# A change to a kernel

A Trainium2 kernel in raw Bass. Each change is traced through the code before it is run; then its result is given, and at the end why.

## The inputs

From the reference program:

~~~python
kernel_name = 'mk_vit_tower_cls_d4_tok_img1024_r4_e944b1'
~~~

The reference program's inputs, by name, type and shape:

~~~text
x: float32 [8, 256, 256, 1]
cls_tok: float32 [1, 1, 256]
L0_tok_Wa: float32 [1024, 1]
L0_tok_ba: float32 [1]
L0_tok_Wd1: float32 [3072, 3]
L0_tok_bd1: float32 [3]
L0_tok_Wd2: float32 [12288, 3]
L0_tok_bd2: float32 [3]
L0_tok_Wd3: float32 [49152, 3]
L0_tok_bd3: float32 [3]
L0_attn_Wk: float32 [64, 256]
L0_attn_Wv: float32 [64, 256]
L0_attn_Wq: float32 [64, 256]
L0_attn_Wg: float32 [1, 256]
L0_attn_bg: float32 [1]
L0_attn_Wo: float32 [256, 64]
L0_ffn_norm_scale: float32 [256]
L0_ffn_w_router: float32 [8, 256]
L0_ffn_w_up: float32 [8, 1024, 256]
L0_ffn_w_down: float32 [8, 256, 512]
L1_attn_Wq_down: float32 [256, 1024]
L1_attn_Wk_down: float32 [256, 1024]
L1_attn_Wv_down: float32 [256, 1024]
L1_attn_Wq_up_c: float32 [64, 8]
L1_attn_Wq_up_e: float32 [64, 8]
L1_attn_Wk_up_c: float32 [64, 8]
L1_attn_Wk_up_e: float32 [64, 8]
L1_attn_Wv_up: float32 [64, 16]
L1_attn_Wc: float32 [256, 256]
L1_ffn_w_router: float32 [16, 256]
L1_ffn_gate_up_proj: float32 [16, 256, 1024]
L1_ffn_down_proj: float32 [16, 512, 256]
L1_ffn_w_gate: float32 [512, 256]
L1_ffn_w_up: float32 [512, 256]
L1_ffn_w_down: float32 [256, 512]
L2_attn_Win_f: float32 [1024, 256]
L2_attn_convw_f: float32 [512, 4]
L2_attn_convb_f: float32 [512]
L2_attn_Wx_f: float32 [80, 512]
L2_attn_Wdt_f: float32 [512, 16]
L2_attn_bdt_f: float32 [512]
L2_attn_Alog_f: float32 [512, 32]
L2_attn_Dp_f: float32 [512]
L2_attn_Wout_f: float32 [256, 512]
L2_attn_ln_g_f: float32 [256]
L2_attn_ln_b_f: float32 [256]
L2_attn_Win_b: float32 [1024, 256]
L2_attn_convw_b: float32 [512, 4]
L2_attn_convb_b: float32 [512]
L2_attn_Wx_b: float32 [80, 512]
L2_attn_Wdt_b: float32 [512, 16]
L2_attn_bdt_b: float32 [512]
L2_attn_Alog_b: float32 [512, 32]
L2_attn_Dp_b: float32 [512]
L2_attn_Wout_b: float32 [256, 512]
L2_attn_ln_g_b: float32 [256]
L2_attn_ln_b_b: float32 [256]
L2_attn_Wfuse: float32 [256, 512]
L2_attn_bfuse: float32 [256]
L2_ffn_gate_w: float32 [8, 256]
L2_ffn_down_w: float32 [8, 64, 256]
L2_ffn_down_b: float32 [8, 64]
L2_ffn_up_w: float32 [8, 256, 64]
L2_ffn_up_b: float32 [8, 256]
L3_attn_W_Q: float32 [256, 256]
L3_attn_W_K: float32 [256, 256]
L3_attn_W_V: float32 [256, 256]
L3_attn_W_K_prime: float32 [256, 256]
L3_attn_W_O: float32 [256, 256]
L3_attn_alpha: float32 []
L3_ffn_router_w: float32 [32, 256]
L3_ffn_router_b: float32 [32]
L3_ffn_weights1: float32 [32, 256, 64]
L3_ffn_bias1: float32 [32, 64]
L3_ffn_weights2: float32 [32, 64, 256]
L3_ffn_bias2: float32 [32, 256]
~~~

## The kernel

This version passes the check below. Parts that the changes do not touch are left out, as marked.

~~~python
from contextlib import ExitStack
import numpy as np
import concourse.bass as bass
from concourse import mybir
F32 = mybir.dt.float32
BF16 = mybir.dt.bfloat16
U32 = mybir.dt.uint32
ALU = mybir.AluOpType
ACT = mybir.ActivationFunctionType
AX = mybir.AxisListType.X
P = 128
B = 8
D = 256
C = D // P
IMG = 256
T = IMG + 1
TP = 3 * P
BANK = 512
# ... lines 19 to 24 left out
def signal(nc, ctx, name):
    return ctx.enter_context(nc.semaphore(name))
# ... lines 27 to 43 left out
    k.sems = ExitStack()
    k.dve_link, k.act_link, k.pool_link, k.ln_free, k.ln_mean, k.ln_var, k.ln_sqd, k.ln_cent, k.ln_std, k.ln_log, k.ffn_out = k.shared = [
        signal(nc, k.sems, name + "_" + n) for n in SHARED]
def close_section(k, sems):
    if k.old is not None:
        k.old.close()
    k.old, k.stale = k.sems, [*sems, *k.shared]
# ... lines 51 to 75 left out
def section_tokens(nc, k, img, wa, wd, tok_b):
    rows = [IMG >> l for l in range(4)]
    cols = [8 >> l for l in range(4)]
    BB = 2
    G = 32
    open_section(nc, k, "tokens")
    with ExitStack() as ctx:
        sb = lambda name, shape: ctx.enter_context(nc.sbuf_tensor("tok_" + name, shape, F32))
# ... lines 84 to 216 left out
def layer_norm(nc, k, block, first=0):
    sq, rstd, ps = [k.ln_sq, k.ln_cen], k.ln_rstd, k.ln_ps
    def tensor(pe, use=None):
        def mean(i):
# ... lines 221 to 278 left out
def section_memory(nc, k, wqv, wk, wg, bg, wo):
    M = 64
# ... lines 281 to 284 left out
    with ExitStack() as ctx:
        sb = lambda name, shape: ctx.enter_context(nc.sbuf_tensor("mem_" + name, shape, F32))
        ps = lambda name, shape: ctx.enter_context(nc.psum_tensor("mem_" + name, shape, F32))
# ... lines 288 to 469 left out
U = B * G
RING, NB, NE = 3, 6, 4
# ... lines 472 to 510 left out
def section_attention(nc, k, tag, causal, scale, con, w_q, w_k, w_v, w_o, fold=None, rope=None, w_k2=None, alpha=None, normed=0):
    A = 2 if w_k2 is not None else 1
    QS = 2 if rope else 1
# ... lines 514 to 516 left out
    with ExitStack() as ctx:
        sb = lambda name, shape, dt=F32: ctx.enter_context(nc.sbuf_tensor(tag + "_" + name, shape, dt))
        ps = lambda name, shape: ctx.enter_context(nc.psum_tensor(tag + "_" + name, shape, F32))
        wq, wk = sb("wq", [P, QS, C, G * P]), sb("wk", [P, A, C, G * P])
# ... lines 521 to 529 left out
        pl = sb("pl", [HEADS, 2, A, 256])
# ... lines 531 to 546 left out
        free = [signal(nc, k.sems, tag + "_free%d" % n) for n in range(RING)]
# ... lines 548 to 563 left out
        with nc.Block() as block:
# ... lines 565 to 624 left out
            def _(pe):
# ... lines 626 to 672 left out
                def scores(u, a, jp):
                    row, col = 0 <= u + 1 < U, 0 <= u < U
# ... lines 675 to 727 left out
                def values(u, a):
                    i, g = u // G, u % G
                    ua = u * A + a
                    if ua >= 2:
                        pe.wait_ge(s["os_in"], ua - 1)
                    dst = po[:, ua % 2]
                    if A == 2:
                        read_out(pe, "lk", u)
                        pe.wait_ge(s["vl_in"], i + 1)
                        nc.tensor.matmul(dst[:, 0:256], vlb[:, i % 2, g].rearrange("p j w -> p (j w)"), pl[:, u % 2, a, :], start=True, stop=False)
                    read_out(pe, "v", i)
                    read_out(pe, "s2", u, a, 1)
                    read_out(pe, "s2", u, a, 0)
                    for t in range(2):
                        for jp in (1, 0):
                            e = (ua * 2 + 1 - jp) % NE
                            for o in range(2):
                                j = 2 * jp + o
                                q0 = t * P if causal else 0
                                ins = nc.tensor.matmul(dst[32 * j:32 * j + 32, q0:256], va[:, i % 2, t, g * J4 + j, :], ex[:, e, o, t * 256:t * 256 + 256 - q0],
                                                       start=(A == 1 and t == 0), stop=(t == 1))
                    ins.then_inc(s["av_done"], 1)
# ... lines 750 to 819 left out
            def _(act):
# ... lines 821 to 851 left out
                def invert(u):
                    done(act, "d", u)
                    if u >= 2:
                        act.wait_ge(s["og_in"], u - 1)
                    r = rc[:, u % 2].rearrange("p a t -> p (a t)")
                    nc.scalar.activation(r, bank("d", u)[:, 0, 0:A * 256], ACT.Ln).then_inc(s["log_in"], 1)
                    act.wait_ge(s["log_in"], u + 1)
                    released(nc.scalar.activation(r, r, ACT.Exp, scale=-1.0), "d", u)
# ... lines 860 to 1035 left out
def section_mamba(nc, k, con, dirs, bfuse, normed=0):
# ... lines 1037 to 1039 left out
    with ExitStack() as ctx:
        sb = lambda name, shape, dt=F32: ctx.enter_context(nc.sbuf_tensor("ssm_" + name, shape, dt))
        ps = lambda name, shape: ctx.enter_context(nc.psum_tensor("ssm_" + name, shape, F32))
# ... lines 1043 to 1065 left out
        py = ps("py", [P, 2, BANK])
# ... lines 1067 to 1073 left out
        SUB = 4 * NCH
# ... lines 1075 to 1091 left out
            def link(ins):
                n[0] += 1
                assert n[0] <= per
                ins.then_inc(sem, 1)
                eng.wait_ge(sem, u * per + n[0])
            return link
        with nc.Block() as block:
# ... lines 1099 to 1152 left out
                    def link(ins, w):
                        n[0] += w
                        ins.then_inc(s["soft_link"], w)
                        pool.wait_ge(s["soft_link"], u * 3 * DJ + n[0])
# ... lines 1157 to 1383 left out
            def _(act):
# ... lines 1385 to 1464 left out
                def body(u, v, d, before, after):
                    for n in range(NCH):
# ... lines 1467 to 1476 left out
                        for m in range(4):
                            free = Turn(u, SUB, 4)(4 * (n - 1) + m + 1) if n or before is not None else None
# ... lines 1479 to 1540 left out
            def _(dve):
# ... lines 1542 to 1551 left out
                nc.vector.tensor_tensor(w_out[:], w_out[:], w_mid[:].unsqueeze(3).broadcast_to([P, 2, DJ, D]), ALU.subtract).then_inc(s["w_ready"], 1)
# ... lines 1553 to 1563 left out
                def out_last(u):
                    dve.wait_ge(s["sum_l"], u + 1)
                    nc.vector.tensor_reduce(y_l[:, 0, :], t_l[:], AX, ALU.add).then_inc(s["y_last"], 1)
                def scale(u):
                    dve.wait_ge(s["std"], u + 1)
                    nc.vector.tensor_tensor(k.ln_cen[:], k.ln_cen[:], pm[:, 1, 0:T].unsqueeze(1).broadcast_to([P, C, T]), ALU.mult).then_inc(s["scaled"], 1)
# ... lines 1570 to 1578 left out
                def product(u, v, p):
# ... lines 1580 to 1584 left out
                    nc.vector.tensor_tensor(b2, b2, dtu2[:, v, j:j + 1, 0:L].broadcast_to([P, 2, L]), ALU.mult).then_inc(s["b_set"], 1)
# ... lines 1586 to 1620 left out
def section_adapters(nc, k, w_g, w_d, b_d, w_u, b_u):
    E, BN = 8, 64
    HC = E * BN // P
    open_section(nc, k, "adapters")
    with ExitStack() as ctx:
        sb = lambda name, shape, dt=F32: ctx.enter_context(nc.sbuf_tensor("ada_" + name, shape, dt))
        ps = lambda name, shape: ctx.enter_context(nc.psum_tensor("ada_" + name, shape, F32))
        wg, wd, wu = sb("wg", [P, C, E]), sb("wd", [P, C, E * BN]), sb("wu", [P, HC, D])
        bd, bu = sb("bd", [P, HC]), sb("bu", [P, C, E])
        iota = sb("iota", [P, E])
# ... lines 1631 to 1639 left out
        pl = ps("pl", [P, BANK])
        ph = ps("ph", [P, 2, 2, BANK])
        py = k.ln_ps
        s = {n: signal(nc, k.sems, "ada_" + n) for n in "w_in pooled logits sm_in sm_out diag_set spread gates_set h_done h_act h_scaled y_done y_out".split()}
        ln_tensor, ln_scalar, ln_vector = layer_norm(nc, k, None)
        with nc.Block() as block:
# ... lines 1646 to 1651 left out
            def _(pe):
# ... lines 1653 to 1677 left out
                nc.tensor.matmul(pl[:, 0:B * E], k.ones[0:B, 0:P], diag[:].rearrange("p b e -> p (b e)"), start=True, stop=True).then_inc(s["spread"], 1)
# ... lines 1679 to 1699 left out
            def _(dve):
# ... lines 1701 to 1705 left out
                def scale(i):
# ... lines 1707 to 1719 left out
                nc.vector.tensor_scalar(lg[:], pl[0:B, 0:E], st[:, 0:1], None, ALU.subtract).then_inc(s["sm_in"], 1)
# ... lines 1721 to 1736 left out
                nc.vector.tensor_tensor(diag[:], wt[:].unsqueeze(1).broadcast_to([B, B, E]), k.ident[0:B, 0:B].unsqueeze(2).broadcast_to([B, B, E]), ALU.mult).then_inc(s["diag_set"], 1)
# ... lines 1738 to 1753 left out
NTOK = B * T
NCK = -(-NTOK // P)
def chunk_width(m):
    return min(P, NTOK - m * P)
NTOK = B * T
NCK = -(-NTOK // P)
def chunk_width(m):
    return min(P, NTOK - m * P)
def section_sparse(nc, k, tag, E, top, w_router, w_up, w_down, b_router=None, scale=None, shared=False, ahead=0):
    K = 2 if top == "softmax2" else 1
    rms = top == "softmax2"
    glu = top != "one"
# ... lines 1766 to 1772 stand in the diff
    with ExitStack() as ctx:
# ... lines 1774 to 1784 stand in the diff
        hotb = sb("hotb", [P, E, NCK], BF16)
        mx, st, gt = sb("mx", [P, 2, NCK]), sb("st", [P, NCK]), sb("gt", [P, 3, NCK])
# ... lines 1787 to 1793 stand in the diff
        tok = sb("tok", [P, NCK, 2 * E + D])
        rstd = sb("rstd", [P, 2, 1 + rms, T])
        if rms:
            xn, eps2 = sb("xn", [P, 2, C, T]), sb("eps2", [P, 1])
        xr, xt = sb("xr", [P, XR, D]), sb("xt", [P, 2, C, P])
        if glu:
            up, down = sb("up", [P, WR, C, 2 * HID]), sb("down", [P, WR, J, D])
            act_g, hid, ht = sb("actg", [P, HID]), sb("hid", [P, 2, HID]), sb("ht", [P, J, P])
# ... lines 1802 to 1823 stand in the diff
        chunks_of = [[m for m in range(NCK) if (m * P + chunk_width(m) - 1) // T == i] for i in range(B)]
        n_r = 3 + (1 if rms else 0) + (1 if top == "one" else 0)
        flat = lambda ap: ap.rearrange("p c b t -> p c (b t)")
        xf, hf = flat(k.x[:]), flat(k.h[:])
        per_chunk = lambda ap: ap.unsqueeze(2).broadcast_to([P, NCK, E])
        per_expert = lambda ap: ap.unsqueeze(1).broadcast_to([P, NCK, E])
        turned_view = lambda ap: ap.rearrange("p e m -> p m e")
# ... lines 1831 to 1836 stand in the diff
            return pu[:, 0, v, 0:EH * NCK] if EH < E else pz[:, 1, 0:E * NCK]
        with nc.Block() as block:
            @block.sync
            def _(sp):
                sp.dma_start(w_r[:], w_router).then_inc(s["r_in"], 16)
                sp.dma_start(iota[:], k.iota.partition_broadcast(P)).then_inc(s["r_in"], 16)
                sp.dma_start(tri_f[:], k.tri).then_inc(s["r_in"], 16)
                if rms:
                    sp.dma_start(sc[:], scale).then_inc(s["r_in"], 16)
                if top == "one":
                    sp.dma_start(rb[:], b_router.partition_broadcast(P)).then_inc(s["r_in"], 16)
# ... lines 1848 to 1855 stand in the diff
                    if b >= WR:
                        sp.wait_ge(s["y_ps"], b - WR + 1)
                    if shared and b == WR - 1:
                        sp.wait_ge(s["sh_out"], B)
                    e = sp.value_load(eb[0:1, b:b + 1], min_val=0, max_val=E - 1)
                    if glu:
                        sp.dma_start(up[:, v], w_up[bass.ds(e, 1)].rearrange("o p c f -> p (o c) f")).then_inc(wsem[v], 16)
# ... lines 1863 to 1903 stand in the diff
                    if i >= 2:
                        pe.wait_ge(s["cent"], i - 1)
                    for c in range(C):
                        ins = nc.tensor.matmul(pu[:, i % 2, 0, 0:T], k.mean[:], k.h[:, c, i % B, :], start=(c == 0), stop=(c == C - 1))
                    ins.then_inc(s["mean"], 1)
                def variance(i):
                    pe.wait_ge(s["sqd"], i + 1)
                    if i >= 2:
                        pe.wait_ge(s["log"], i - 1)
                    for c in range(C):
                        ins = nc.tensor.matmul(pu[:, i % 2, 1, 0:T], k.mean[:], sq[i % 2][:, c, :], start=(c == 0), stop=(c == C - 1))
                    ins.then_inc(s["var"], 1)
                def turn_and_route(i):
                    if i == 0:
                        pe.wait_ge(s["rw_set"], 1)
                    for m in chunks_of[i]:
                        w = chunk_width(m)
                        at = slice(m * P, m * P + w)
                        pe.wait_ge(s["free"], i + 1)
                        if m >= 2:
                            pe.wait_ge(s["tok_out"], m - 1)
                        for c in range(C):
                            ins = nc.tensor.matmul(pl[0:w, m % 2, c * (E + P):(c + 1) * (E + P)], xf[:, c, at], rw[:, c, :], start=True, stop=True)
                        ins.then_inc(s["turned"], 1)
# ... lines 1928 to 1959 left out
                if shared:
                    pe.wait_ge(s["s_in"], 32)
                    pe.wait_ge(s["tok_out"], NCK)
                    for i in range(2):
                        shared_image(i)
                pe.wait_ge(s["hot_in"], 1)
                for v, (lo, hi) in enumerate(halves):
                    h2 = hotb[:, lo:hi, :].rearrange("p e m -> p (e m)")
# ... lines 1968 to 1977 stand in the diff
                    pe.wait_ge(xsem[b % XR], 16 * (b // XR + 1))
                    if b >= XB:
                        pe.wait_ge(s["xt_in"], b - XB + 1)
                    for c in range(C):
                        ins = nc.tensor.transpose(px(b)[:, c * P:c * P + P], xr[:, b % XR, c * P:c * P + P], k.ident[:])
                    ins.then_inc(s["xt_ps"], 1)
                def widen(b, g):
                    if g or not glu:
                        pe.wait_ge(s["xt_in"], b + 1)
                        pe.wait_ge(wsem[b % WR], (32 if glu else 16) * (b // WR + 1))
                        if b >= 2:
                            pe.wait_ge(s["hid_in"], b - 1)
# ... lines 1990 to 1994 left out
                    ins.then_inc(s["up_done"], 1)
                def turn_hidden(b):
                    pe.wait_ge(s["hid_in"], b + 1)
                    if b:
                        pe.wait_ge(s["ht_in"], b)
                    for j in range(J):
                        ins = nc.tensor.transpose(pz[:, 0, j * P:j * P + P], hid[:, b % 2, j * P:j * P + P], k.ident[:])
                    ins.then_inc(s["ht_ps"], 1)
                def narrow(b):
                    pe.wait_ge(s["ht_in"] if glu else s["hid_in"], b + 1)
                    if b:
                        pe.wait_ge(s["y_in"], b)
# ... lines 2007 to 2011 left out
                    ins.then_inc(s["y_ps"], 1)
                for b in range(XB):
                    turn_rows(b)
                for b in range(NBLK + 1):
                    if b < NBLK:
                        widen(b, 1)
                    if glu:
                        if b:
                            turn_hidden(b - 1)
                        if b < NBLK:
                            widen(b, 0)
                    if b + XB < NBLK:
                        turn_rows(b + XB)
                    if b:
                        narrow(b - 1)
# ... lines 2027 to 2043 stand in the diff
                    if m - 3 in ends:
                        variance(B + ends[m - 3])
            @block.scalar
            def _(act):
                act.preload_act_table_set("natural_log_exp_and_others")
                def square(i):
                    act.wait_ge(s["cent"], i + 1)
                    if i >= 2:
                        act.wait_ge(s["var"], i - 1)
                    nc.scalar.activation(sq[i % 2][:], k.x[:, :, i % B, :], ACT.Square).then_inc(s["sqd"], 1)
                def root(i):
                    act.wait_ge(s["var"], i + 1)
                    if i >= 2:
                        act.wait_ge(s["free"], i - 1)
                    if rms and i < B:
                        nc.scalar.activation(rstd[:, i % 2, 1], pu[:, i % 2, 1, 0:T], ACT.Ln, bias=eps2[:, 0:1], scale=1.0 + 1e-6)
                    nc.scalar.activation(rstd[:, i % 2, 0], pu[:, i % 2, 1, 0:T], ACT.Ln, bias=k.eps[:, 0:1]).then_inc(s["log"], 1)
                    act.wait_ge(s["log"], i + 1)
                    r = rstd[:, i % 2] if i < B else rstd[:, i % 2, 0]
                    nc.scalar.activation(r, r, ACT.Exp, scale=-0.5).then_inc(s["std"], 1)
                def take_tokens(i):
                    for m in chunks_of[i]:
                        w = chunk_width(m)
                        act.wait_ge(s["turned"], m + 1)
                        nc.scalar.copy(tok[0:w, m, :], pl[0:w, m % 2, 0:2 * E + D]).then_inc(s["tok_out"], 1)
# ... lines 2069 to 2077 left out
                if glu:
                    act.wait_ge(s["gate_in"], 1)
                    nc.scalar.activation(gt[:, 2, :], gt[:, 2, :], ACT.Exp).then_inc(s["exp_in"], 1)
                if top == "sigmoid1":
                    act.wait_ge(s["gate_set"], 1)
                    act.wait_ge(s["tok_out"], NCK)
                    for m in range(NCK):
                        w = chunk_width(m)
                        nc.scalar.activation(tok[0:w, m, rows], tok[0:w, m, rows], ACT.Copy, scale=gt[0:w, 0, m:m + 1]).then_inc(s["tok_set"], 1)
# ... lines 2087 to 2092 stand in the diff
                        if n >= 2:
                            act.wait_ge(s["sh_hid"], n - 1)
                        nc.scalar.activation(sg[:, n % 2, :], pu[:, n % 2, 1, 0:T], ACT.Silu).then_inc(s["sh_act"], 1)
                def take_rows(b):
                    act.wait_ge(s["xt_ps"], b + 1)
                    if b >= 2:
                        act.wait_ge(s["up_done"], 2 * (b - 1))
                    nc.scalar.copy(xt[:, b % 2].rearrange("p c t -> p (c t)"), px(b)[:, 0:D]).then_inc(s["xt_in"], 1)
                def activate(b):
                    if glu:
                        act.wait_ge(s["up_done"], 2 * b + 1)
                        if b:
                            act.wait_ge(s["hid_in"], b)
                        nc.scalar.activation(act_g[:], pu[:, b % 2, 1, :], ACT.Silu).then_inc(s["g_act"], 1)
                    else:
                        act.wait_ge(s["up_done"], b + 1)
                        if b >= 2:
                            act.wait_ge(s["y_ps"], b - 1)
                        nc.scalar.activation(ht[0:64, b % 2, :], pu[0:64, b % 2, 0, 0:P], ACT.Relu, bias=wt[0:64, b % WR, 128 + D:129 + D]).then_inc(s["hid_in"], 1)
                def take_result(b):
                    act.wait_ge(s["y_ps"], b + 1)
# ... lines 2114 to 2121 stand in the diff
                    if b < NBLK:
                        activate(b)
                    if glu and b + 1 < NBLK:
                        take_rows(b + 1)
                    if b:
                        take_result(b - 1)
                if ahead:
                    act.preload_act_table_set("natural_log_exp_and_others")
                for i in range(ahead + 1):
                    if i < ahead:
                        square(B + i)
                    if i:
                        root(B + i - 1)
# ... lines 2135 to 2141 stand in the diff
                link(nc.vector.memset(lg[:, NCK - 1, :], 0.0))
                nc.vector.memset(keep[:, :, 0:1], 0.0)
                nc.vector.memset(valid[:, NCK - 1:NCK], 0.0)
                if not glu:
# ... lines 2146 to 2148 left out
                def center(i):
                    dve.wait_ge(s["mean"], i + 1)
                    nc.vector.tensor_tensor(k.x[:, :, i % B, :], k.h[:, :, i % B, :], pu[:, i % 2, 0, 0:T].unsqueeze(1).broadcast_to([P, C, T]), ALU.subtract).then_inc(s["cent"], 1)
                def normalize(i):
                    dve.wait_ge(s["std"], i + 1)
                    xb = k.x[:, :, i % B, :]
                    by = lambda g: rstd[:, i % 2, g].unsqueeze(1).broadcast_to([P, C, T])
                    if rms and i < B:
                        if i >= 2:
                            dve.wait_ge(s["skipped"], i - 1)
                        nc.vector.tensor_tensor(xn[:, i % 2], xb, by(0), ALU.mult).then_inc(s["xn_set"], 1)
                        dve.wait_ge(s["xn_set"], i + 1)
# ... lines 2161 to 2164 left out
                    ins.then_inc(s["free"], 1)
                center(0)
                center(1)
                dve.wait_ge(s["r_in"], 16 * n_r)
                nc.vector.tensor_copy(tri[:], tri_f[:])
# ... lines 2170 to 2175 stand in the diff
                ins.then_inc(s["rw_set"], 1)
                for i in range(B):
                    if 0 < i < B - 1:
                        center(i + 1)
                    normalize(i)
                dve.wait_ge(s["tok_out"], NCK)
                wl = chunk_width(NCK - 1)
                for part in ((slice(0, P), slice(0, NCK - 1)), (slice(0, wl), slice(NCK - 1, NCK))):
# ... lines 2184 to 2195 left out
                if K == 2:
                    nc.vector.tensor_tensor(gt[:, 2, :], mx[:, 1, :], mx[:, 0, :], ALU.subtract).then_inc(s["gate_in"], 1)
                    link(nc.vector.tensor_tensor(wk[:], hot[:, 0], hot[:, 1], ALU.add))
                    nc.vector.tensor_tensor(turned_view(hotb[:]), wk[:], per_chunk(valid[:]), ALU.mult).then_inc(s["hot_in"], 1)
                else:
                    if glu:
                        nc.vector.tensor_scalar(gt[:, 2, :], mx[:, 0, :], -1.0, None, ALU.mult).then_inc(s["gate_in"], 1)
                    nc.vector.tensor_tensor(turned_view(hotb[:]), hot[:, 0], per_chunk(valid[:]), ALU.mult).then_inc(s["hot_in"], 1)
                if glu:
                    dve.wait_ge(s["exp_in"], 1)
                    link(nc.vector.tensor_scalar(gt[:, 0, :], gt[:, 2, :], 1.0, None, ALU.add))
# ... lines 2207 to 2215 stand in the diff
                def shared_add(i):
                    dve.wait_ge(s["sh_out"], i + 1)
                    nc.vector.tensor_tensor(k.h[:, :, i, :], k.h[:, :, i, :], pl[:, :, 0:T], ALU.add).then_inc(s["sh_add"], 1)
# ... lines 2219 to 2225 left out
                dve.wait_ge(s["ranked"], 1)
# ... lines 2227 to 2233 left out
                link(nc.vector.tensor_reduce(eb_f[:], ebc[:], AX, ALU.add))
                link(nc.vector.tensor_scalar(eb[:], eb_f[:], float(E - 1), None, ALU.min))
                link(nc.vector.tensor_tensor(nb[:], binc[:], nb[:], ALU.subtract))
                for v, (lo, hi) in enumerate(halves):
                    grid = lambda ap: ap.rearrange("p (e m) -> p e m", m=NCK)
                    link(nc.vector.tensor_tensor(pos[:, lo:hi, :], inc[:, lo:hi, :], grid(total_ps(v)), ALU.subtract))
                    link(nc.vector.tensor_tensor(pos[:, lo:hi, :], pos[:, lo:hi, :], grid(rank_ps(v)), ALU.add))
# ... lines 2241 to 2251 stand in the diff
                    if b >= 2:
                        dve.wait_ge(s["ht_ps"], b - 1)
                    nc.vector.tensor_tensor(hid[:, b % 2, :], pu[:, b % 2, 0, :], act_g[:], ALU.mult).then_inc(s["hid_in"], 1)
                def take_hidden(b):
                    dve.wait_ge(s["ht_ps"], b + 1)
                    if b:
                        dve.wait_ge(s["y_ps"], b)
                    nc.vector.tensor_copy(ht[:].rearrange("p j t -> p (j t)"), pz[:, 0, :]).then_inc(s["ht_in"], 1)
                def take_rows(b):
                    dve.wait_ge(s["xt_ps"], b + 1)
                    if b >= 2:
                        dve.wait_ge(s["up_done"], b - 1)
                    nc.vector.tensor_copy(xt[:, b % 2].rearrange("p c t -> p (c t)"), px(b)[:, 0:D]).then_inc(s["xt_in"], 1)
# ... lines 2265 to 2267 left out
                if glu:
                    for b in range(NBLK + 1):
                        if b:
                            take_hidden(b - 1)
                        if b < NBLK:
                            multiply(b)
                if rms:
# ... lines 2275 to 2290 stand in the diff
                    if m - 1 in ends:
                        center(B + ends[m - 1])
                    if m - 4 in ends:
                        normalize(B + ends[m - 4])
# ... lines 2295 to 2301 stand in the diff
        k = Kit()
        k.const_set, k.loads, k.stored, k.passed = [signal(nc, ctx, name) for name in ("const_set", "loads", "stored", "passed")]
        k.old, k.stale = None, []
# ... lines 2305 to 2309 left out
        k.mean = sb("mean", [P, P])
        k.ident = sb("ident", [P, P])
# ... lines 2312 to 2315 left out
        k.iota, k.tri, k.ctx = a["iota"], a["tri"], ctx
# ... lines 2317 to 2347 left out
def kmajor(w):
    K, M = w.shape
    return np.ascontiguousarray(w.reshape(K // P, P, M).transpose(1, 0, 2))
def kmajors(w):
    E, K, M = w.shape
    return np.ascontiguousarray(w.reshape(E, K // P, P, M).transpose(0, 2, 1, 3))
def pad_rows(w):
    M = w.shape[1]
    q = w.reshape(G, J4, DH, M)
    return np.concatenate([q, np.zeros_like(q)], axis=2).reshape(G, P, M).transpose(1, 0, 2)
def pad_cols(w):
    K = w.shape[0]
    q = w.reshape(K, HEADS, DH)
    return kmajor(np.concatenate([q, np.zeros_like(q)], axis=2).reshape(K, HEADS * 32))
def rope_tables():
# ... lines 2363 to 2370 left out
    return np.tile(tab, (1, 4, 1)).transpose(1, 0, 2)
# ... lines 2372 to 2381 left out
    return c.transpose(1, 0, 2), np.stack([mask, mask.T], axis=1), ind
def layouts(i):
# ... lines 2384 to 2390 left out
    a["tok_b"] = np.concatenate([i["L0_tok_bd1"], i["L0_tok_bd2"], i["L0_tok_bd3"], i["L0_tok_ba"]])
    a["mem_wqv"] = kmajor(np.concatenate([i["L0_attn_Wq"].T, i["L0_attn_Wv"].T], axis=1))
    a["mem_wk"] = kmajor(i["L0_attn_Wk"].T)
# ... lines 2394 to 2400 stand in the diff
    a["moe0_up"] = kmajors(i["L0_ffn_w_up"].transpose(0, 2, 1))
    a["moe0_down"] = kmajors(i["L0_ffn_w_down"].transpose(0, 2, 1))
    a["moe1_r"] = kmajor(i["L1_ffn_w_router"].T)
    gu = i["L1_ffn_gate_up_proj"]
    shared_up = np.concatenate([i["L1_ffn_w_up"].T, i["L1_ffn_w_gate"].T], axis=1)
    a["moe1_up"] = kmajors(np.concatenate([np.concatenate([gu[:, :, 512:], gu[:, :, :512]], axis=2), shared_up[None]]))
    a["moe1_down"] = kmajors(np.concatenate([i["L1_ffn_down_proj"], i["L1_ffn_w_down"].T[None]]))
# ... lines 2408 to 2410 left out
    turned = np.arange(8) ^ 1
# ... lines 2412 to 2461 left out
~~~

## The check

Each version is built for the chip and then run in the instruction-level simulator with its race detector on. The run must end, and the outputs must be finite and agree with the reference within bounds. A version can fail by a data race, a semaphore race, a deadlock, NaN or inf, wrong values, a read of memory that it has not written, or a refusal by the build. The simulator fills memory that was never written with NaN and refuses most reads of bytes that still belong to an earlier tile. The race detector takes semaphore waits and drains, with what follows from them, as order. Queue order serves between TensorE's matmuls and transposes, except in the row-tile case below; on another engine it does not order a compute instruction's write after an earlier compute instruction's read, whatever the distance. It also counts as data races, when nothing orders them, two engines on one PSUM bank and 32-partition quadrant, reads included; two matmuls from different row tiles of one tiling mode into one bank and quadrant; and two Pool instructions in which different Q7 cores both read or both write the same 16 partitions, the cores being counted from each operand's start partition. A wait on an engine's compute instruction covers its earlier compute instructions. Most reads of SBUF or PSUM bytes last written under another tensor's name are refused, padding included.

## Change 1, to the kernel above

~~~diff
--- before.py
+++ after.py
@@ -1766,7 +1766,9 @@
     NBLK = (K * NTOK + E * (P - 1)) // P
     HID = 512
     J = HID // P
-    WR, XR, YR, GR = (3, 4, 3, 4) if glu else (6, 6, 4, 4)
+    WR, XR, YR, GR = (3, 4, 3, 6) if glu else (6, 6, 4, 6)
+    NR = K * NCK
+    ROWS = NCK * P
     XB = 1 if glu else 2
     EH = E // 2 if E > 16 else E
     open_section(nc, k, tag)
@@ -1774,11 +1776,17 @@
         sb = lambda name, shape, dt=F32: ctx.enter_context(nc.sbuf_tensor(tag + "_" + name, shape, dt))
         ps = lambda name, shape: ctx.enter_context(nc.psum_tensor(tag + "_" + name, shape, F32))
         w_r, rb, sc = sb("wr", [P, C, E]), sb("rb", [P, E]), sb("sc", [P, C])
-        iota = sb("iota", [P, 48])
+        iota = sb("iota", [P, P])
         iorev, k128 = sb("iorev", [P, E]), sb("k128", [P, NCK])
         tri_f, tri = sb("trif", [P, P]), sb("tri", [P, P], BF16)
         oneb = sb("oneb", [P, P], BF16)
-        zero, valid = sb("zero", [P, D]), sb("valid", [P, NCK])
+        valid = sb("valid", [P, NCK])
+        pid, spare = sb("pid", [P, 1]), sb("spare", [P, NBLK])
+        blk, place = sb("blk", [P, K, NCK]), sb("place", [P, K, NCK])
+        at_row, at_blk = sb("atrow", [P, NR, P], BF16), sb("atblk", [P, NR, 3, NBLK], BF16)
+        inv, row = sb("inv", [P, 3, NBLK]), sb("row", [P, 2, NBLK])
+        row_x, row_y = sb("rowx", [P, NBLK], U32), sb("rowy", [P, NBLK], U32)
+        gdiag = sb("gdiag", [P, K, NCK, P]) if K == 2 else None
         keep = sb("keep", [P, EH, NCK])
         lg, wk = sb("lg", [P, NCK, E]), sb("wk", [P, NCK, E])
         hot = sb("hot", [P, K, NCK, E])
@@ -1787,7 +1795,7 @@
         inc, pos = sb("inc", [P, E, NCK]), sb("pos", [P, E, NCK])
         cmp_ = sb("cmp", [P, E, NCK])
         nb, binc = sb("nb", [P, E]), sb("binc", [P, E])
-        slot_f, slot = sb("slotf", [P, 2, NCK]), sb("slot", [P, 2, NCK], U32)
+        slot_f = sb("slotf", [P, K, NCK])
         ebc = sb("ebc", [1, NBLK, E])
         eb_f, eb = sb("ebf", [1, NBLK]), sb("eb", [1, NBLK], mybir.dt.int32)
         rw = sb("rw", [P, C, E + P])
@@ -1802,22 +1810,22 @@
         else:
             wt, ht = sb("wt", [P, WR, 2 * 64 + D + 1]), sb("ht", [64 + 1, 2, P])
         yo = sb("yo", [P, YR, D])
-        yg, ym = sb("yg", [P, GR, K, D]), sb("ym", [P, 2, D])
+        yg = sb("yg", [P, GR, K, D])
         sg, sh = (sb("sg", [P, 2, T]), sb("sh", [P, 2, T])) if shared else (None, None)
         pu = ps("pu", [P, 2, 2, BANK])
         pz = ps("pz", [P, 2, BANK])
         pl = k.ln_ps
-        x_dram = nc.dram_tensor(tag + "_x_dram", [NBLK * P, D], F32).ap()
-        y_dram = nc.dram_tensor(tag + "_y_dram", [NBLK * P, D], F32).ap()
-        names = ("r_in s_in zero_set zeroed rw_set mean cent sqd var log std free xn_set skipped turned tok_out hot_in ranked gate_in exp_in gate_set "
-                 "tok_set routed xt_ps xt_in up_done g_act hid_in ht_ps ht_in y_ps y_in mixed ym_ps combined "
+        x_dram = nc.dram_tensor(tag + "_x_dram", [NTOK, D], F32).ap()
+        y_dram = nc.dram_tensor(tag + "_y_dram", [K * ROWS + NBLK * P, D], F32).ap()
+        y_back = y_dram[0:K * ROWS].rearrange("(j r) d -> r j d", j=K)
+        names = ("r_in s_in x_out pid_set onehot inverted row_x_set row_y_set gdiag_set rw_set mean cent sqd var log std free xn_set skipped turned tok_out hot_in ranked gate_in exp_in gate_set "
+                 "tok_set routed xt_ps xt_in up_done g_act hid_in ht_ps ht_in y_ps y_in mixed combined "
                  "sh_up sh_act sh_hid sh_out sh_add").split()
         s = {n: signal(nc, k.sems, tag + "_" + n) for n in names}
         wsem = [signal(nc, k.sems, tag + "_w_in%d" % v) for v in range(WR)]
-        xsem = [signal(nc, k.sems, tag + "_x_in%d" % v) for v in range(XR)]
-        ysem = [signal(nc, k.sems, tag + "_y_out%d" % v) for v in range(YR)]
-        scattered = signal(nc, k.ctx, tag + "_scattered")
-        gsem = [signal(nc, k.ctx, tag + "_g_in%d" % v) for v in range(GR)]
+        xsem = [signal(nc, k.ctx, tag + "_x_in%d" % v) for v in range(XR)]
+        ysem = [signal(nc, k.ctx, tag + "_y_out%d" % v) for v in range(YR)]
+        gsem = [signal(nc, k.sems, tag + "_g_in%d" % v) for v in range(GR)]
         sq = [k.ln_sq, k.ln_cen]
         rows = slice(E, E + D)
         ends = {((i + 1) * T - 1) // P: i for i in range(ahead)}
@@ -1831,6 +1839,8 @@
         halves = [(0, EH)] + ([(EH, E)] if EH < E else [])
         def px(b):
             return pl[:, 0] if glu else pz[:, b % 2]
+        def slots_ps():
+            return pz[:, 0, 0:3 * NBLK].rearrange("p (q b) -> p q b", q=3)
         def rank_ps(v):
             return pz[:, v, 0:EH * NCK]
         def total_ps(v):
@@ -1848,8 +1858,6 @@
                 if shared:
                     sp.dma_start(up[:, WR - 1], w_up[E]).then_inc(s["s_in"], 16)
                     sp.dma_start(down[:, WR - 1], w_down[E]).then_inc(s["s_in"], 16)
-                sp.wait_ge(s["zero_set"], 1)
-                sp.dma_start(x_dram.rearrange("(r p) d -> p r d", p=P), zero[:].unsqueeze(1).broadcast_to([P, NBLK, D])).then_inc(s["zeroed"], 16)
                 clear_stale(sp, k)
                 def load_weights(b):
                     v = b % WR
@@ -1863,41 +1871,43 @@
                         sp.dma_start(down[:, v], w_down[bass.ds(e, 1)].rearrange("o p c f -> p (o c) f")).then_inc(wsem[v], 16)
                     else:
                         sp.dma_start(wt[:, v], w_up[bass.ds(e, 1)].rearrange("o p f -> p (o f)")).then_inc(wsem[v], 16)
-                def load_rows(b):
-                    if b >= XR:
-                        sp.wait_ge(s["xt_ps"], b - XR + 1)
-                    sp.dma_start(xr[:, b % XR], x_dram[b * P:b * P + P]).then_inc(xsem[b % XR], 16)
+                for m in range(NCK):
+                    w = chunk_width(m)
+                    sp.wait_ge(s["tok_set"], m + 1)
+                    sp.dma_start(x_dram[m * P:m * P + w], tok[0:w, m, rows]).then_inc(s["x_out"], 16)
                 sp.wait_ge(s["routed"], 1)
-                ahead = WR - 1
-                for b in range(ahead):
+                for b in range(NBLK):
                     load_weights(b)
-                sp.wait_ge(scattered, 16 * K * NCK)
-                for b in range(ahead):
-                    load_rows(b)
-                for b in range(ahead, NBLK):
-                    load_rows(b)
-                    load_weights(b)
+                for v in range(YR):
+                    sp.wait_ge(ysem[v], 16 * len(range(v, NBLK, YR)))
+                for m in range(NCK):
+                    w = chunk_width(m)
+                    if m >= GR:
+                        sp.wait_ge(s["mixed"], m - GR + 1)
+                    sp.dma_start(yg[0:w, m % GR], y_back[m * P:m * P + w]).then_inc(gsem[m % GR], 16)
             @block.gpsimd
             def _(pool):
                 if rms:
                     for i in range(B):
                         pool.wait_ge(s["xn_set"], i + 1)
                         nc.gpsimd.tensor_tensor(k.h[:, :, i, :], k.h[:, :, i, :], xn[:, i % 2], ALU.add).then_inc(s["skipped"], 1)
-                pool.wait_ge(s["zeroed"], 16)
-                pool.wait_ge(s["routed"], 1)
-                for m in range(NCK):
-                    w = chunk_width(m)
-                    pool.wait_ge(s["tok_set"], m + 1)
-                    for j in range(K):
-                        nc.gpsimd.indirect_dma_start(x_dram, bass.IndirectOffsetOnAxis(ap=slot[0:w, j, m:m + 1], axis=0), tok[0:w, m, rows], None).then_inc(scattered, 16)
-                for v in range(YR):
-                    pool.wait_ge(ysem[v], 16 * len(range(v, NBLK, YR)))
-                for m in range(NCK):
-                    w = chunk_width(m)
-                    if m >= GR:
-                        pool.wait_ge(s["mixed"], m - GR + 1)
-                    for j in range(K):
-                        nc.gpsimd.indirect_dma_start(yg[0:w, m % GR, j, :], None, y_dram, bass.IndirectOffsetOnAxis(ap=slot[0:w, j, m:m + 1], axis=0)).then_inc(gsem[m % GR], 16)
+                pool.wait_ge(s["x_out"], 16 * NCK)
+                pool.wait_ge(s["row_x_set"], 1)
+                def fetch(b):
+                    if b >= XR:
+                        pool.wait_ge(s["xt_ps"], b - XR + 1)
+                    nc.gpsimd.indirect_dma_start(xr[:, b % XR], None, x_dram, bass.IndirectOffsetOnAxis(ap=row_x[:, b:b + 1], axis=0)).then_inc(xsem[b % XR], 16)
+                def send(b):
+                    if b == 0:
+                        pool.wait_ge(s["row_y_set"], 1)
+                    pool.wait_ge(s["y_in"], b + 1)
+                    nc.gpsimd.indirect_dma_start(y_dram, bass.IndirectOffsetOnAxis(ap=row_y[:, b:b + 1], axis=0), yo[:, b % YR, :], None).then_inc(ysem[b % YR], 16)
+                behind = XR + XB + 1
+                for b in range(NBLK + behind):
+                    if b < NBLK:
+                        fetch(b)
+                    if b >= behind:
+                        send(b - behind)
             @block.tensor
             def _(pe):
                 def mean(i):
@@ -1968,10 +1978,20 @@
                     nc.tensor.matmul(rank_ps(v), tri[:], h2, start=True, stop=True)
                     ins = nc.tensor.matmul(total_ps(v), oneb[:], h2, start=True, stop=True)
                 ins.then_inc(s["ranked"], 1)
+                def invert():
+                    pe.wait_ge(s["onehot"], 1)
+                    for n in range(NR):
+                        ins = nc.tensor.matmul(slots_ps(), at_row[:, n, :], at_blk[:, n], start=(n == 0), stop=(n == NR - 1))
+                    ins.then_inc(s["inverted"], 1)
                 if shared:
                     for i in range(2, B):
                         shared_image(i)
+                        if i == 3:
+                            invert()
                     pe.wait_ge(s["sh_add"], B)
+                else:
+                    invert()
+                pe.wait_ge(s["row_x_set"], 1)
                 pe.wait_ge(s["tok_out"], NCK)
                 pe.wait_ge(s["routed"], 1)
                 def turn_rows(b):
@@ -2027,17 +2047,19 @@
                 pe.wait_ge(s["y_in"], NBLK)
                 for m in range(NCK):
                     w = chunk_width(m)
-                    if K == 2:
-                        pe.wait_ge(s["mixed"], m + 1)
-                        src = ym[0:w, m % 2, :]
-                    else:
-                        pe.wait_ge(gsem[m % GR], 16 * (m // GR + 1))
-                        src = yg[0:w, m % GR, 0, :]
+                    pe.wait_ge(gsem[m % GR], 16 * (m // GR + 1))
+                    if m == 0 and K == 2:
+                        pe.wait_ge(s["gdiag_set"], 1)
                     if m >= 2:
                         pe.wait_ge(s["combined"], m - 1)
                     for c in range(C):
-                        ins = nc.tensor.transpose(pl[:, m % 2, c * P:c * P + w], src[:, c * P:c * P + P], k.ident[0:w, 0:w])
-                    ins.then_inc(s["ym_ps"] if K == 2 else s["mixed"], 1)
+                        dst, y = pl[:, m % 2, c * P:c * P + w], yg[0:w, m % GR, :, c * P:c * P + P]
+                        if K == 2:
+                            for j in range(K):
+                                ins = nc.tensor.matmul(dst, y[:, j, :], gdiag[0:w, j, m, 0:w], start=(j == 0), stop=(j == K - 1))
+                        else:
+                            ins = nc.tensor.transpose(dst, y[:, 0, :], k.ident[0:w, 0:w])
+                    ins.then_inc(s["mixed"], 1)
                     if m - 1 in ends:
                         pe.wait_ge(s["combined"], m)
                         mean(B + ends[m - 1])
@@ -2087,6 +2109,12 @@
                 else:
                     act.wait_ge(s["tok_out"], NCK)
                     act.sem_inc(s["tok_set"], NCK)
+                if K == 2:
+                    act.wait_ge(s["gate_set"], 1)
+                    for j in range(K):
+                        for m in range(NCK):
+                            ins = nc.scalar.activation(gdiag[:, j, m, :], k.ident[:], ACT.Copy, scale=gt[:, j, m:m + 1])
+                    ins.then_inc(s["gdiag_set"], 1)
                 if shared:
                     for n in range(B * J):
                         act.wait_ge(s["sh_up"], n + 1)
@@ -2114,8 +2142,6 @@
                     if b >= YR:
                         act.wait_ge(ysem[b % YR], 16 * (b // YR))
                     nc.scalar.activation(yo[:, b % YR, :], pl[:, 1, 0:D], ACT.Copy if glu else ACT.Relu).then_inc(s["y_in"], 1)
-                    act.wait_ge(s["y_in"], b + 1)
-                    act.dma_start(y_dram[b * P:b * P + P], yo[:, b % YR, :]).then_inc(ysem[b % YR], 16)
                 if glu:
                     take_rows(0)
                 for b in range(NBLK + 1):
@@ -2135,7 +2161,6 @@
             @block.vector
             def _(dve):
                 link = Link(dve, k.dve_link)
-                nc.vector.memset(zero[:], 0.0).then_inc(s["zero_set"], 1)
                 nc.vector.memset(keep[:], 1.0)
                 nc.vector.memset(oneb[:], 1.0)
                 nc.vector.memset(valid[:], 1.0)
@@ -2170,6 +2195,10 @@
                 nc.vector.tensor_scalar(iorev[:], iota[:, 0:E], -1.0, float(E), ALU.mult, ALU.add)
                 link(nc.vector.tensor_scalar(k128[:], iota[:, 0:NCK], float(P), None, ALU.mult))
                 link(nc.vector.memset(valid[0:chunk_width(NCK - 1), NCK - 1:NCK], 1.0))
+                link(nc.vector.tensor_reduce(pid[:], tri_f[:], AX, ALU.add))
+                link(nc.vector.tensor_scalar(pid[:], pid[:], -1.0, float(P - 1), ALU.mult, ALU.add))
+                link(nc.vector.tensor_scalar(spare[:], iota[:, 0:NBLK], float(P), float(K * ROWS), ALU.mult, ALU.add))
+                link(nc.vector.tensor_scalar(spare[:], spare[:], pid[:, 0:1], None, ALU.add))
                 for c, (at, eye) in enumerate(((0, E), (P, 0))):
                     nc.vector.tensor_copy(rw[:, c, at:at + E], w_r[:, c, :])
                     ins = nc.vector.tensor_copy(rw[:, c, eye:eye + P], k.ident[:])
@@ -2207,9 +2236,8 @@
                     ins = nc.vector.reciprocal(gt[:, 0, :], gt[:, 0, :])
                     if K == 2:
                         link(ins)
-                        link(nc.vector.tensor_tensor(gt[:, 1, :], gt[:, 2, :], gt[:, 0, :], ALU.mult))
-                    else:
-                        ins.then_inc(s["gate_set"], 1)
+                        ins = nc.vector.tensor_tensor(gt[:, 1, :], gt[:, 2, :], gt[:, 0, :], ALU.mult)
+                    ins.then_inc(s["gate_set"], 1)
                 def shared_hidden(n):
                     dve.wait_ge(s["sh_act"], n + 1)
                     nc.vector.tensor_tensor(sh[:, n % 2, :], pu[:, n % 2, 0, 0:T], sg[:, n % 2, :], ALU.mult).then_inc(s["sh_hid"], 1)
@@ -2241,11 +2269,40 @@
                 link(nc.vector.scalar_tensor_tensor(out=pos[:], in0=nb[:].unsqueeze(2).broadcast_to([P, E, NCK]), scalar=float(P), in1=pos[:], op0=ALU.mult, op1=ALU.add))
                 for j in range(K):
                     link(nc.vector.tensor_tensor(wk[:], hot[:, j], turned_view(pos[:]), ALU.mult))
-                    link(nc.vector.tensor_reduce(slot_f[:, j, :], wk[:], AX, ALU.add))
-                nc.vector.tensor_copy(slot[:, 0:K, :], slot_f[:, 0:K, :]).then_inc(s["routed"], 1)
+                    ins = nc.vector.tensor_reduce(slot_f[:, j, :], wk[:], AX, ALU.add)
+                    ins.then_inc(s["routed"], 1) if j == K - 1 else link(ins)
+                dve.wait_ge(s["routed"], 1)
+                link(nc.vector.tensor_scalar(blk[:], slot_f[:], 1.0 / P, -(P - 1) / (2.0 * P), ALU.mult, ALU.add))
+                link(nc.vector.tensor_scalar(blk[:], blk[:], 12582912.0, None, ALU.add))
+                link(nc.vector.tensor_scalar(blk[:], blk[:], -12582912.0, None, ALU.add))
+                link(nc.vector.scalar_tensor_tensor(out=place[:], in0=blk[:], scalar=-float(P), in1=slot_f[:], op0=ALU.mult, op1=ALU.add))
+                link(nc.vector.tensor_scalar(blk[:], blk[:], 1.0, None, ALU.add))
+                link(nc.vector.tensor_tensor(blk[:], blk[:], valid[:].unsqueeze(1).broadcast_to([P, K, NCK]), ALU.mult))
+                over = lambda ap, n: ap.rearrange("p j m -> p (j m)").unsqueeze(2).broadcast_to([P, NR, n])
+                each = lambda ap, n: ap.unsqueeze(1).broadcast_to([P, NR, n])
+                link(nc.vector.tensor_tensor(at_blk[:, :, 0, :], over(blk[:], NBLK), each(iota[:, 1:NBLK + 1], NBLK), ALU.is_equal))
+                nc.vector.tensor_scalar(at_blk[:, :, 1, :], at_blk[:, :, 0, :], pid[:, 0:1], None, ALU.mult)
+                nc.vector.tensor_tensor(at_blk[:, :, 2, :], at_blk[:, :, 0, :], iota[:, 0:NR].unsqueeze(2).broadcast_to([P, NR, NBLK]), ALU.mult)
+                nc.vector.tensor_tensor(at_row[:], over(place[:], P), each(iota[:], P), ALU.is_equal).then_inc(s["onehot"], 1)
+                def take_rows_of_slots():
+                    dve.wait_ge(s["inverted"], 1)
+                    link(nc.vector.tensor_copy(inv[:], slots_ps()))
+                    link(nc.vector.scalar_tensor_tensor(out=row[:, 0, :], in0=inv[:, 2, :], scalar=float(P), in1=inv[:, 1, :], op0=ALU.mult, op1=ALU.add))
+                    if K == 2:
+                        link(nc.vector.tensor_scalar(row[:, 1, :], row[:, 0, :], float(ROWS), -float(ROWS), ALU.is_ge, ALU.mult))
+                        link(nc.vector.tensor_tensor(row[:, 1, :], row[:, 1, :], row[:, 0, :], ALU.add))
+                    nc.vector.tensor_copy(row_x[:], row[:, K - 1, :]).then_inc(s["row_x_set"], 1)
+                    link(nc.vector.tensor_tensor(inv[:, 0, :], inv[:, 0, :], spare[:], ALU.mult))
+                    link(nc.vector.tensor_tensor(inv[:, 0, :], spare[:], inv[:, 0, :], ALU.subtract))
+                    link(nc.vector.tensor_tensor(row[:, 0, :], row[:, 0, :], inv[:, 0, :], ALU.add))
+                    nc.vector.tensor_copy(row_y[:], row[:, 0, :]).then_inc(s["row_y_set"], 1)
                 if shared:
                     for i in range(2, B):
                         shared_image(i)
+                        if i == 3:
+                            take_rows_of_slots()
+                else:
+                    take_rows_of_slots()
                 def multiply(b):
                     dve.wait_ge(s["g_act"], b + 1)
                     dve.wait_ge(s["up_done"], 2 * b + 2)
@@ -2275,16 +2332,7 @@
                     dve.wait_ge(s["skipped"], B)
                 for m in range(NCK):
                     w = chunk_width(m)
-                    if K == 2:
-                        dve.wait_ge(gsem[m % GR], 32 * (m // GR + 1))
-                        if m >= 2:
-                            dve.wait_ge(s["ym_ps"], m - 1)
-                        y = yg[0:w, m % GR]
-                        link(nc.vector.tensor_scalar(ym[0:w, m % 2, :], y[:, 0, :], gt[0:w, 0, m:m + 1], None, ALU.mult))
-                        nc.vector.scalar_tensor_tensor(out=ym[0:w, m % 2, :], in0=y[:, 1, :], scalar=gt[0:w, 1, m:m + 1], in1=ym[0:w, m % 2, :], op0=ALU.mult, op1=ALU.add).then_inc(s["mixed"], 1)
-                        dve.wait_ge(s["ym_ps"], m + 1)
-                    else:
-                        dve.wait_ge(s["mixed"], m + 1)
+                    dve.wait_ge(s["mixed"], m + 1)
                     src = pl[:, m % 2, 0:C * P].rearrange("p (c t) -> p c t", c=C)[:, :, 0:w]
                     dst = hf[:, :, m * P:m * P + w]
                     nc.vector.tensor_tensor(dst, dst, src, ALU.add).then_inc(s["combined"], 1)
@@ -2295,7 +2343,7 @@
                 dve.wait_ge(s["combined"], NCK)
                 if ahead:
                     dve.wait_ge(s["free"], B + ahead)
-        close_section(k, [*s.values(), *wsem, *xsem, *ysem])
+        close_section(k, [*s.values(), *wsem, *gsem])
 def build(nc, a, out, last):
     with ExitStack() as ctx:
         sb = lambda name, shape, dt=F32: ctx.enter_context(nc.sbuf_tensor(name, shape, dt))
@@ -2394,7 +2442,7 @@
     a["mem_wg"] = i["L0_attn_Wg"].reshape(C, P).T
     a["mem_bg"] = i["L0_attn_bg"]
     a["mem_wo"] = i["L0_attn_Wo"].T
-    a["iota"] = np.arange(48, dtype=np.float32)
+    a["iota"] = np.arange(P, dtype=np.float32)
     a["tri"] = np.triu(np.ones((P, P), np.float32), 1)
     a["moe0_r"] = kmajor(i["L0_ffn_w_router"].T)
     a["moe0_scale"] = i["L0_ffn_norm_scale"].reshape(C, P).T
~~~

### Trace

1. Hunks in diff order:
 - GR becomes 6; NR = K*NCK and ROWS = NCK*P are new.
 - New SBUF: pid, spare, blk, place, at_row, at_blk (bf16), inv, row, row_x, row_y, gdiag. iota grows to [P, P]. zero, slot and ym go.
 - x_dram becomes [NTOK, D]; y_dram becomes [K*ROWS + NBLK*P, D], with view y_back.
 - Semaphores: zero_set, zeroed, ym_ps, scattered go; x_out, pid_set, onehot, inverted, row_x_set, row_y_set, gdiag_set come.
 - slots_ps lies on pz bank 0.
 - sp stores tok, loads all weights, then reads y back. Pool gathers xr and scatters yo.
 - PE gets invert and a gate matmul. ACT builds gdiag and loses the y store. DVE builds one-hots and row numbers. close_section and the iota input change.

2. Sizes. B=8, T=257 give NTOK=2056, NCK=17, last width 8, ROWS=2176. The old iota of 48 suggests NBLK up to about 47, so slots_ps takes at most about 3*47=141 fp32 of a 512-word bank. For K=2 the growth is gdiag 17408 bytes, at_row 8704, at_blk about 8 KiB and yg 4096, less 3 KiB. The visible large tiles (up 24576, down 12288, tok about 18 KB, k.x and k.h 16448 each) leave tens of KiB. Not every tile is printed, so no exact total is possible.

3. Is pid the partition number? "tri" is triu with offset 1, so row p sums to 127-p; times -1 plus 127 gives p. The reduce runs after `dve.wait_ge(s["r_in"], 16 * n_r)`, and each step is linked. spare[p,b] = 128b + K*ROWS + p, its top value K*ROWS + 128*NBLK - 1, the last row of y_dram.

4. Block split. slot/128 - 127/256: remainder 0 gives b-0.496, remainder 127 gives b+0.496. Adding and removing 12582912.0 in separate stored fp32 steps rounds both to b. place = slot - 128b is formed before blk gets +1. Padding rows (chunk 16, partitions 8 up) get blk*valid = 0, which never equals iota 1..NBLK, so their at_blk rows are zero. slot_f at padding comes from hot and pos, which the old code also read whole; their finiteness rests on the lg memset and unseen lines.

5. Inversion. `at_row[:, n, :]` as stationary and `at_blk[:, n]` as moving sum over source partitions to [place, 3, NBLK]: occupancy, p, n. Values up to 127 and 33 are exact in bf16, and each output has at most one nonzero term. n = j*17+m, so row = 128n + p = j*2176 + token. For K=2, is_ge 2176 times -2176 restores the token. Empty slots give token 0 for the gather, in bounds of 2056 rows, and row_y = spare for the scatter. Full slots give spare - spare = 0 added. Destinations are distinct.

6. Does DVE overwrite row under the row_x copy when K=1? `nc.vector.tensor_copy(row_x[:], row[:, K - 1, :])` reads row[:,0], later rewritten. Between them stand two linked operations on inv, and a wait on a later DVE instruction covers the copy. Ordered. The unlinked at_blk planes 1 and 2 are covered by the onehot increment on the last operation.

7. PSUM bank pz[:,0]. DVE's reads of rank_ps precede onehot, which invert awaits. invert opens with start at n=0 and accumulates in one bank. DVE copies inv after inverted; PE waits row_x_set before turn_rows or turn_hidden touches pz. In the shared case the images visibly use pu and pl.
 Can DVE and PE block each other at i==3? Both place the step after image 3. The earlier pair at image 1 (PE's hot_in/rank, DVE's ranked) has the same shape, so PE's image i needs nothing from DVE's image i+1. The shared_image body is left out.

8. x path. ACT sets tok_set to 17 at once, or one per chunk for sigmoid1. sp stores chunk m after m+1, and Pool waits 16*17=272, the full total. Gathers fill xr slot b%XR after xt_ps ≥ b-XR+1; PE waits xsem per slot. The DMA page of the Trainium skill says only the full sixteen means landed; each slot has one transfer in flight. Weight loads no longer sit behind row loads and, once sp is past `tok_set` and `routed`, wait only on y_ps and sh_out.

9. Pool order, glu: XR=4, XB=1, behind=6, YR=3. fetch(0..3) are free; fetch(4) needs turn_rows(0). At trip 6, fetch(6) needs turn_rows(2), in PE iteration 1; then send(0) needs y_in 1 from narrow(0), also iteration 1, after that turn. Trip 20: fetch(20) needs turn_rows(16), PE iteration 15, before narrow(14). ACT must have passed take_result(12), which needs send(9); Pool has issued up to send(13). Then send(14) needs take_result(14), which needs send(11). No cycle.
 Non-glu: XR=6, XB=2, behind=9, YR=4. fetch(20) needs turn_rows(14), iteration 12, before narrow(11); send(10) is already out, and take_result(11) needs send(7). Last trip is NBLK+behind-1, sending NBLK-1. It holds.

10. yo. ACT writes and increments y_in; Pool awaits b+1 and scatters; ACT awaits `16 * (b // YR)` before reuse. The removed ACT wait served only its own store, which is gone too. sp waits every ysem total before y_back. For j and m it reads rows j*2176+128m, w of them; each is a valid assignment, thus written. Spare rows are never read.

11. Combine. yg slot m%6 is refilled after mixed ≥ m-5; gsem counts 16 per slot use, now one DMA carrying both j. PE: `matmul(dst, y[:, j, :], gdiag[0:w, j, m, 0:w]...)` gives y transposed times the gate, [128, w], summed over j. The c=1 start clears bits in the same bank but c=0 is already complete, and by the PSUM page data stays. pl[:, m%2] is rewritten after combined ≥ m-1, so DVE is off that bank.

12. gdiag. gate_set now rides on the gt[:,1] product, whose input gt[:,0] was linked; the increment covers both. ACT then scales k.ident by a [P,1] pointer and PE awaits gdiag_set at m=0. DVE reaches gate_set after exp_in, issued earlier by ACT, so no loop.

13. Semaphores and neighbours. The dropped zero memset had only the zero_set wait and zeroed wait, both removed. xsem and ysem, now fed by Pool DMA, leave the clear list, with per-tag names; gsem, now sp, joins it. pid_set is unused and harmless. Total semaphore count grows by about ten per section; the other sections' counts are not printed. The local `ahead = WR - 1` went with its only users. iota uses in unseen lines (ebc, adapters) cannot be judged.

14. Weighing: nothing fails on the printed lines. The riskiest new access is the row-indexed scatter into y_dram read back by sp; it is closed by `sp.wait_ge(ysem[v], 16 * len(range(v, NBLK, YR)))`. Residual risks are unseen iota slices and resource totals. The forecast is a pass.

Verdict before the run: it passes the check (chance of passing: 81 in 100).

### Result

The version passed the check. It also gave the right result on a Trainium2 chip.

## Why change 1 passed

A near version produced NaN or inf:

~~~text
NonfiniteError: moe0_y_dram has 7936 nan elements, 12.109375%
~~~

From that version to this one:

~~~diff
--- before.py
+++ after.py
@@ -2274,6 +2274,6 @@
                 dve.wait_ge(s["routed"], 1)
                 link(nc.vector.tensor_scalar(blk[:], slot_f[:], 1.0 / P, -(P - 1) / (2.0 * P), ALU.mult, ALU.add))
-                link(nc.vector.tensor_scalar(blk[:], blk[:], 8388608.0, None, ALU.add))
-                link(nc.vector.tensor_scalar(blk[:], blk[:], -8388608.0, None, ALU.add))
+                link(nc.vector.tensor_scalar(blk[:], blk[:], 12582912.0, None, ALU.add))
+                link(nc.vector.tensor_scalar(blk[:], blk[:], -12582912.0, None, ALU.add))
                 link(nc.vector.scalar_tensor_tensor(out=place[:], in0=blk[:], scalar=-float(P), in1=slot_f[:], op0=ALU.mult, op1=ALU.add))
                 link(nc.vector.tensor_scalar(blk[:], blk[:], 1.0, None, ALU.add))
~~~

The near version broke at the block split. `blk` must become an integer, because `at_blk` compares `blk` + 1 with `iota[:, 1:NBLK + 1]` by `is_equal`.

Remainder r in block b gives b + (2r - 127)/256. In block 0 this is negative for r up to 63. Around 12582912 (1.5 × 2^23) fp32 values are 1 apart on both sides, so `tensor_scalar(blk[:], blk[:], 12582912.0, None, ALU.add)` and its subtraction return 0.

The near version used 8388608 (2^23), below which fp32 values are 0.5 apart. In block 0, r = 0 to 31 lies below -0.25 and becomes -0.5. Then `blk` + 1 is 0.5, no column matches, and those 32 slots look empty: they gather token 0 and scatter to `spare` rows. Their real rows in `y_dram` stay unwritten.

The message fits: 7936 elements are 31 rows of 256, and 12.109375% makes the read 65536 elements, which is one `y_back` chunk of 128 rows, K = 2. The 32nd row is likely in a later chunk. The rule is fp32 spacing, applied to the code; the unwritten NaN fill is the check's.

The trace in hindsight. The forecast was right. Step 4 decided it: it tested remainders 0 and 127 and found that the add and subtract "rounds both to b". It did not say why the constant must exceed 2^23 by a margin, and step 14 named the scatter into `y_dram`, closed by the `ysem` wait, as the riskiest new access instead.

Step 13 is false in "grows by about ten per section". The names lose 3 and gain 7, `scattered` goes, and `gsem` rises from 4 to 6: net 5.

The pass settles the doubts left on space and semaphore totals (steps 2 and 13), padding `slot_f` (step 4), the left-out `shared_image` body (step 7) and unseen `iota` uses (step 13). Steps 2, 4, 7 and 13 rested on left-out lines.

To carry over. When a change rounds by adding and subtracting a large fp32 constant, test the smallest input, negative ones included: at 2^23 the values below the constant are 0.5 apart, while at 1.5 × 2^23 both sides are 1 apart.
